# A change to a kernel

A Trainium2 kernel in raw Bass. Each change is traced through the code before it is run; then its result is given, and at the end why.

## The inputs

From the reference program:

~~~python
kernel_name = 'mk_early_fusion_d4_tok_img256_r4_585b4f'
~~~

The reference program's inputs, by name, type and shape:

~~~text
x: float32 [4, 1, 64, 64]
txt: float32 [4, 512, 64]
L0_tok_W: float32 [64, 64]
L0_tok_b: float32 [64]
L0_attn_qkv_w: float32 [64, 192]
L0_attn_qkv_b: float32 [192]
L0_attn_proj_w: float32 [64, 64]
L0_attn_proj_b: float32 [64]
L0_attn_ln1_g: float32 [64]
L0_attn_ln1_b: float32 [64]
L0_attn_w1: float32 [64, 256]
L0_attn_b1: float32 [256]
L0_attn_w2: float32 [256, 64]
L0_attn_b2: float32 [64]
L0_attn_ln2_g: float32 [64]
L0_attn_ln2_b: float32 [64]
L0_ffn_Wq_pk: float32 [64, 512]
L0_ffn_pk_keys: float32 [2, 64, 8, 32]
L0_ffn_Wq: float32 [64, 512]
L0_ffn_keys_table: float32 [32768, 64]
L0_ffn_values_table: float32 [32768, 64]
L0_ffn_Wo: float32 [512, 64]
L1_attn_u_w: float32 [192, 64]
L1_attn_u_b: float32 [192]
L1_attn_v_w: float32 [192, 64]
L1_attn_v_b: float32 [192]
L1_attn_o_w: float32 [64, 192]
L1_attn_o_b: float32 [64]
L1_attn_t_w: float32 [64, 64]
L1_attn_t_b: float32 [64]
L1_attn_pos_w: float32 [8, 1]
L1_attn_pos_b: float32 [8]
L1_attn_rpe_lw: float32 [3, 8, 8]
L1_attn_rpe_lb: float32 [3, 8]
L1_attn_out_w: float32 [192, 8]
L1_attn_out_b: float32 [192]
L1_ffn_ln1_w: float32 [64]
L1_ffn_ln2_w: float32 [64]
L1_ffn_wq: float32 [64, 64]
L1_ffn_wk: float32 [32, 64]
L1_ffn_wv: float32 [32, 64]
L1_ffn_wo: float32 [64, 64]
L1_ffn_router_w: float32 [8, 64]
L1_ffn_w1: float32 [8, 170, 64]
L1_ffn_w2: float32 [8, 64, 170]
L1_ffn_w3: float32 [8, 170, 64]
L2_attn_w_in: float32 [192, 64]
L2_attn_b_in: float32 [192]
L2_attn_w_out: float32 [64, 64]
L2_attn_b_out: float32 [64]
L2_attn_gate_w1: float32 [16, 64]
L2_attn_gate_b1: float32 [16]
L2_attn_gate_w2: float32 [1, 16]
L2_attn_gate_b2: float32 [1]
L2_ffn_w1s: float32 [255, 64]
L2_ffn_b1s: float32 [255]
L2_ffn_w2s: float32 [255, 64, 64]
L2_ffn_b2s: float32 [255, 64]
L3_attn_q_weight: float32 [64, 64]
L3_ffn_sW1: float32 [64, 64]
L3_ffn_sb1: float32 [64]
L3_ffn_sW2: float32 [64, 128]
L3_ffn_sb2: float32 [128]
L3_ffn_sW3: float32 [128, 64]
L3_ffn_sb3: float32 [64]
L3_ffn_eW1: float32 [4, 64, 128]
L3_ffn_eb1: float32 [4, 128]
L3_ffn_eW2: float32 [4, 128, 64]
L3_ffn_eb2: float32 [4, 64]
L3_ffn_eW3: float32 [4, 64, 64]
L3_ffn_eb3: float32 [4, 64]
L3_ffn_gW: float32 [64, 4]
L3_ffn_gb: float32 [4]
~~~

## The kernel

This version passes the check below. Parts that the changes do not touch are left out, as marked.

~~~python
from contextlib import ExitStack
import numpy as np
import concourse.bass as bass
from concourse import mybir
from concourse.alu_op_type import AluOpType as ALU
# ... lines 6 to 11 stand in the diff
B = 4
PATCHES = 64
TEXT = 512
SEQ = PATCHES + TEXT
D = 64
CH = 5
# ... lines 18 to 21 left out
BANK = 512
GROUPS = COLS // BANK
# ... lines 24 to 27 left out
        self.engine, self.semaphore, self.before, self.count = engine, semaphore, 0, 0
# ... lines 29 to 40 left out
        self.before, self.count, self.per_turn = turn * per_turn + self.outside, 0, per_turn
    def leave_loop(self, turns):
        assert self.count == self.per_turn, (self.count, self.per_turn)
        self.before, self.count = self.outside + turns * self.per_turn, 0
def wait_apart(engine, passed):
    engine.sem_inc(passed, 1)
class Stage:
# ... lines 48 to 52 left out
        self.stack = ExitStack()
# ... lines 54 to 61 left out
    def sb(self, name, shape, dtype=F32):
        return self.stack.enter_context(self.nc.sbuf_tensor(f"{self.name}_{name}", shape, dtype))
# ... lines 64 to 76 left out
def over(ap, n):
    return ap.unsqueeze(len(ap.shape)).to_broadcast([*ap.shape, n])
def rows_of(ap, n):
    return ap.unsqueeze(1).to_broadcast([ap.shape[0], n, *ap.shape[1:]])
def load_stage(nc, name, loads):
    with Stage(nc, name) as st:
        landed = st.sem("landed")
        with nc.Block() as block:
            @block.sync
            def _(sp):
                for to, of in loads:
                    sp.dma_start(to, of).then_inc(landed, 16)
                sp.wait_ge(landed, 16 * len(loads))
class Loads:
    def __init__(self, nc, st, name, loads):
        self.nc, self.total = nc, 16 * len(loads)
        self.landed = st.sem(name)
        with nc.Block() as block:
            @block.sync
            def _(sp):
                for to, of in loads:
                    sp.dma_start(to, of).then_inc(self.landed, 16)
# ... lines 99 to 103 left out
class LateLoads:
    def __init__(self, st, name, loads):
        self.loads, self.total, self.landed = loads, 16 * len(loads), st.sem(name)
    def issue(self, sp):
        for to, of in self.loads:
            sp.dma_start(to, of).then_inc(self.landed, 16)
# ... lines 110 to 153 left out
def norm_steps(nc, steps, dve, x, out, sq, stat, std_ready, var_ready, eps, use_mean=True, groups=None):
    width = x.shape[-1]
# ... lines 156 to 162 left out
    nc.vector.tensor_scalar(stat[:, 1, :], stat[:, 1, :], 1.0 / width, eps, ALU.mult, ALU.add).then_inc(var_ready, 1)
# ... lines 164 to 168 left out
        for lo in range(0, T, 4):
# ... lines 170 to 172 left out
def norm_stage(nc, core, name, src, eps=LN_EPS, use_mean=True, gain=None, shift=None, first=None,
               dst=None, turn=True, loads=(), prepare=None):
    dst = core.xn if dst is None else dst
    with Stage(nc, name) as st:
# ... lines 177 to 180 left out
        vec, var, std, var2, std2, ready, turned, drained, landed = (
            st.sem(n) for n in ("vector_steps", "var_ready", "std_ready", "var2_ready", "std2_ready",
                                "dst_ready", "turned", "drained", "rows_landed"))
        vecs = [v for v in (gain, shift) if v is not None]
        with nc.Block() as block:
# ... lines 186 to 194 left out
            def _(dve):
# ... lines 196 to 198 left out
                norm_steps(nc, steps, dve, (src if first is None else first)[:, :, :], dst[:, :, :], sq[:, :, :], stat,
                           std, var, eps, use_mean, None if vecs else lambda lo, hi: dve.sem_inc(ready, 1))
# ... lines 201 to 206 left out
            def _(act):
# ... lines 208 to 212 left out
                if turn:
                    for g in range(GROUPS):
                        act.wait_ge(turned, g + 1)
# ... lines 216 to 218 left out
            def _(pe):
                if turn:
                    for t in range(T):
# ... lines 222 to 225 left out
                        if t % 4 == 3:
                            last.then_inc(turned, 1)
def turn_stage(nc, core, name, jobs, tiles=T, loads=(), prepare=None):
    with Stage(nc, name) as st:
        turned, by_scalar, by_vector = st.sem("turned"), st.sem("drained_scalar"), st.sem("drained_vector")
        banks = [(job, g) for job in jobs for g in range((tiles + 3) // 4)]
        full = lambda g: min(4, tiles - 4 * g)
        with nc.Block() as block:
# ... lines 234 to 241 left out
            def _(pe):
                for n, ((_, width, src), g) in enumerate(banks):
# ... lines 244 to 248 left out
                    last.then_inc(turned, 1)
            @block.scalar
            def _(act):
                for n, ((dst, width, _), g) in enumerate(banks):
                    if n % 2 == 0:
                        act.wait_ge(turned, n + 1)
# ... lines 255 to 257 left out
            def _(dve):
                for n, ((dst, width, _), g) in enumerate(banks):
                    if n % 2 == 1:
                        dve.wait_ge(turned, n + 1)
                        nc.vector.tensor_copy(dst[0:width, g * BANK:g * BANK + full(g) * P], core.psum[0:width, n % 8, 0:full(g) * P]
                                              ).then_inc(by_vector, 1)
def product_stage(nc, core, name, terms, width, use, engine="vector", tiles=T, loads=None):
# ... lines 265 to 287 left out
def wide_product_stage(nc, core, name, outputs, use, engine="scalar", loads=None, beside=None):
    jobs = [(g, o) for g in range(GROUPS) for o in range(len(outputs))]
# ... lines 290 to 311 left out
def split_tokens_stage(nc, name, x, s12, s13):
    with Stage(nc, name) as st:
# ... lines 314 to 316 left out
        with nc.Block() as block:
# ... lines 318 to 327 left out
            def _(dve):
                dve.wait_ge(cast, 1)
                nc.vector.tensor_tensor(x, x, part1[:, :], ALU.subtract).then_inc(less, 1)
# ... lines 331 to 333 left out
def split_weights_stage(nc, name, source, s11, s22, s31, chunk):
    pieces, BUFFERS = source.shape[1] // chunk, 4
    with Stage(nc, name) as st:
# ... lines 337 to 339 left out
        with nc.Block() as block:
# ... lines 341 to 372 left out
            def _(dve):
                def third_part(i):
# ... lines 375 to 377 left out
                    nc.vector.tensor_tensor(s31[0:D, at], x[0:D, i % BUFFERS, :], s22[0:D, at], ALU.subtract).then_inc(third, 1)
# ... lines 379 to 385 left out
def add_stage(nc, core, name, *sums):
    with Stage(nc, name) as st:
        vec = st.sem("vector_steps")
# ... lines 389 to 394 left out
def linear_attention_stage(nc, core, I, norm):
    with Stage(nc, "lin") as st:
# ... lines 397 to 412 left out
        projected, copied, copied_v, vec, act_steps, norm_ready, root_ready, feats, turned, drained, consts = (
            st.sem(n) for n in ("projected", "copied", "copied_by_vector", "vector_steps", "scalar_steps", "norm_ready",
                                "root_ready", "features_ready", "turned", "drained", "consts"))
        ps = core.psum
        with nc.Block() as block:
            @block.gpsimd
            def _(pool):
                nc.gpsimd.memset(qkv[:, :, 3 * D:3 * D + 1], 1.0).then_inc(consts, 1)
                nc.gpsimd.memset(upper[:, :], 1.0).then_inc(consts, 1)
                pool.wait_ge(consts, 2)
# ... lines 423 to 425 left out
            def _(pe):
# ... lines 427 to 433 left out
                for part in range(2):
                    for t in range(T):
# ... lines 436 to 440 left out
                        if t % 4 == 3:
                            last.then_inc(turned, 1)
            @block.scalar
            def _(act):
# ... lines 445 to 453 left out
                for g in range(2 * GROUPS):
                    act.wait_ge(turned, g + 1)
# ... lines 456 to 458 left out
            def _(dve):
# ... lines 460 to 473 left out
                scale = stat[:, 2, :].rearrange("p (t s) -> p t s", s=2)
                nc.vector.tensor_tensor(view, view, over(scale, D), ALU.mult).then_inc(norm_ready, 1)
# ... lines 476 to 609 left out
            (slice(3 * P - LEAD, BANK), v[:, 3, :], p[:, 2, SEQ - 2 * P:BANK]),
            (slice(4 * P - LEAD, BANK), v[LEAD:P, 4, :], p[LEAD:P, 1, 0:LEAD]))
SCORE_ORDER = (4, 3, 2, 1, 0)
SCORE_BANKS = (6, 6, 7, 6, 7)
SCORE_FREE = (0, 1, 1, 2, 3)
KEYS = 64
# ... lines 616 to 621 stand in the diff
CHUNKS = KEYS // 2
GROUP_TILES = (2, 4, 4, 4, 4)
STRIPS = ((0, 1, 16), (1, 1, 8), (2, 1, 5), (3, 1, 4), (4, 1, 3), (5, 3, 2), (8, 8, 1))
PAIRED = sum(n * w for _, n, w in STRIPS)
STRIP_AT = [sum(n * w for _, n, w in STRIPS[:i]) for i in range(len(STRIPS))]
def dense_rows_stage(nc, core, I, norm, kept, later):
    with Stage(nc, "pk") as at:
        w_pk = at.sb("w_pk", [D, HEADS * D])
# ... lines 630 to 639 stand in the diff
        rest = at.sb("rest", [P, 2 * HEADS, KEYS])
        vals = at.sb("vals", [P, 2 * HEADS, TOP])
        ids = at.sb("ids", [P, 2 * HEADS, TOP], U32)
        idf = at.sb("idf", [P, 2, HEADS, TOP], BF16)
        cand = at.sb("cand", [P, HEADS, PAIRED])
        fvals = at.sb("fvals", [P, HEADS, TOP])
        depth = at.sb("depth", [P, HEADS, TOP])
        peaks = at.sb("peaks", [P, HEADS])
        sums = at.sb("sums", [P, 4, HEADS])
        logs = at.sb("logs", [P, 4, HEADS])
        count64 = at.sb("count64", [P, KEYS, TOP], BF16)
        ranked = at.sb("ranked", [P, TOP, P], BF16)
# ... lines 652 to 670 stand in the diff
        ps = core.psum
        GROUPS_OF = len(GROUP_TILES)
        first_tile = [sum(GROUP_TILES[:g]) for g in range(GROUPS_OF + 1)]
        jobs = [(g, h) for g in range(GROUPS_OF) for h in range(HEADS)]
        SLOT = 56
        PER_GROUP = HEADS * CHUNKS
# ... lines 677 to 686 left out
        width = lambda k: GROUP_TILES[jobs[k][0]] * P
        with nc.Block() as block:
            @block.sync
            def _(sp):
                def load(k):
                    if k >= 2:
                        sp.wait_ge(acc_done, CHUNKS * (k - 1))
                    sp.dma_start(kv[:, k % 2, :, :].rearrange("p c n -> p (c n)"), I["kv"][jobs[k][1]]
                                 ).then_inc(kv_landed[k % 2], 16)
                def pile(k):
                    g, h = jobs[k]
                    N, b = width(k), k % 2
                    sp.wait_ge(lo_made, k + 1)
                    sp.wait_ge(marks_copied, 2 * first_tile[g + 1])
                    if k >= 2:
                        sp.wait_ge(x_made, CHUNKS * (k - 1))
# ... lines 703 to 711 stand in the diff
                load(0)
                sp.wait_ge(spread_made, 1)
                load(1)
                pile(0)
                for k, (g, h) in enumerate(jobs):
                    if k + 1 < len(jobs):
                        pile(k + 1)
                    sp.wait_ge(acc_copied, k + 1)
                    sp.dma_start(kept[h, :, first_tile[g] * P:first_tile[g + 1] * P], made[:, k % 2, 0:width(k)]
                                 ).then_inc(stored[k % 2], 16)
                    if k + 2 < len(jobs):
                        load(k + 2)
                for s in range(2):
                    sp.wait_ge(stored[s], 16 * len(jobs) // 2)
            @block.gpsimd
            def _(pool):
                nc.gpsimd.iota(count64[:, :, :], [[1, KEYS], [0, TOP]], base=0, channel_multiplier=0,
                               allow_small_or_imprecise_dtypes=True).then_inc(consts, 1)
# ... lines 730 to 739 stand in the diff
                projects = [0]
                def project(t):
                    pe.wait_ge(left_made, turns[0])
                    for c in range(4):
                        last = nc.tensor.matmul(ps[:, 5, c * P:(c + 1) * P], w_pk[:, c * P:(c + 1) * P],
# ... lines 745 to 747 left out
                def sims(t):
                    pe.wait_ge(pk_copied, t + 1)
                    if t:
                        pe.wait_ge(marks_copied, 2 * t)
# ... lines 752 to 755 left out
                def mark(t, h):
# ... lines 757 to 759 left out
                    pe.wait_ge(onehots, HEADS * t + h + 1)
# ... lines 761 to 763 left out
                    last.then_inc(marks_made, 1)
                def turn(k):
                    g, h = jobs[k]
                    pe.wait_ge(normal, g + 1)
                    pe.wait_ge(pk_copied, projects[0])
                    if k:
                        pe.wait_ge(left_made, k)
                    for i in range(GROUP_TILES[g]):
                        last = nc.tensor.transpose(ps[:, 5, i * P:(i + 1) * P],
                                                   logits[:, g % 2, i, h, :, :].rearrange("p s n -> p (s n)"), core.ident[:, :])
                    last.then_inc(turned, 1)
                    turns[0] += 1
                def spread_chunk(n):
                    k, c = n // CHUNKS, n % CHUNKS
# ... lines 778 to 789 stand in the diff
                    if c == 0:
                        pe.wait_ge(kv_landed[k % 2], 16 * (k // 2 + 1))
                        if k:
                            pe.wait_ge(acc_copied, k)
                    pe.wait_ge(w_made, n + 1)
# ... lines 795 to 800 stand in the diff
                    sims(t)
                    for h in range(HEADS):
                        mark(t, h)
                turn(0)
                project(first_tile[1])
                sims(first_tile[1])
                total = len(jobs) * CHUNKS
                for n in range(total):
# ... lines 809 to 820 left out
                    k, c = n // CHUNKS, n % CHUNKS
                    if k + 1 < len(jobs) and c == turn_at(k):
# ... lines 823 to 826 left out
            def _(act):
# ... lines 828 to 833 left out
                def copy_sims(t):
                    act.wait_ge(sims_made, t + 1)
                    if t >= 2:
                        act.wait_ge(split, t - 1)
                    nc.scalar.activation(sim[:, t % 2, :, :], ps[:, 6:8, :].rearrange("p b (q n) -> p (b q) n", n=KEYS),
# ... lines 839 to 842 left out
                def log_sums(g):
                    n = GROUP_TILES[g]
                    act.wait_ge(summed, first_tile[g + 1])
                    nc.scalar.activation(logs[:, 0:n, :], sums[:, 0:n, :], ACT.Ln).then_inc(logged, 1)
                def copy_marks(t, side):
                    g = max(i for i in range(GROUPS_OF) if first_tile[i] <= t)
                    i = t - first_tile[g]
                    act.wait_ge(marks_made, HEADS * t + 4 * side + 4)
                    nc.scalar.activation(marks[:, g % 2, 4 * side:4 * side + 4, i * P:(i + 1) * P],
                                         ps[:, 6 + side, :].rearrange("p (h n) -> p h n", n=P), ACT.Copy
                                         ).then_inc(marks_copied, 1)
# ... lines 854 to 862 stand in the diff
                        act.wait_ge(stored[k % 2], 16 * (k // 2))
                    nc.scalar.activation(made[:, k % 2, 0:width(k)], ps[:, 4, 0:width(k)], ACT.Copy).then_inc(acc_copied, 1)
                for b in range(B):
                    last = nc.scalar.activation(xc[:, b * SEQ:(b + 1) * SEQ], core.xnT[0:D, b * PAD:b * PAD + SEQ], ACT.Copy)
                last.then_inc(xc_made, 1)
                for t in range(GROUP_TILES[0]):
                    copy_pk(t)
# ... lines 870 to 877 stand in the diff
                    exp_top(t)
                    copy_marks(t, 0)
# ... lines 880 to 886 stand in the diff
                    k, c = n // CHUNKS, n % CHUNKS
                    act.wait_ge(x_made, n + 1)
                    if n >= 2:
                        act.wait_ge(w_made, n - 1)
                    nc.scalar.activation(E[:, n % 2, 0:width(k)], ps[:, 2 + n % 2, 0:width(k)], ACT.Exp).then_inc(e_made, 1)
# ... lines 892 to 902 left out
                            log_sums(first_tile.index(t + 1) - 1)
                        for side in range(2):
                            if i == MARK_AT[4 * side + 3] + 1:
                                copy_marks(t, side)
                    if k + 1 < len(jobs):
# ... lines 908 to 914 stand in the diff
                steps = Steps(dve, vec)
                def choose(t):
                    g = max(i for i in range(GROUPS_OF) if first_tile[i] <= t)
                    X = sim[:, t % 2, :, :]
                    dve.wait_ge(sims_copied, t + 1)
                    if t:
                        dve.wait_ge(split, t)
                        steps.settle()
                    for lo, of in ((0, X), (8, rest)):
                        for q in range(2 * HEADS):
                            steps.add(nc.vector.max(vals[:, q, lo:lo + 8], of[:, q, :]))
# ... lines 926 to 928 left out
                        for q in range(2 * HEADS):
                            steps.add(nc.vector.max_index(ids[:, q, lo:lo + 8], vals[:, q, lo:lo + 8], of[:, q, :]))
                            if q % 4 == 3:
                                yield
                        if lo == 0:
                            for q in range(2 * HEADS):
                                steps.add(nc.vector.match_replace(rest[:, q, :], vals[:, q, 0:8], of[:, q, :], LOWEST))
# ... lines 936 to 938 left out
                    for (a, n, w), lo in zip(STRIPS, STRIP_AT):
# ... lines 940 to 961 left out
                    for (a, n, w), lo in zip(STRIPS, STRIP_AT):
                        of = cand[:, :, lo:lo + n * w].rearrange("p h (a b) -> p h a b", b=w)
# ... lines 964 to 971 left out
                    for h in range(HEADS):
                        if HEADS * t + h >= 2:
                            dve.wait_ge(marks_made, HEADS * t + h - 1)
                        steps.do(nc.vector.tensor_tensor(onehot[:, h % 2, :, :, :],
                                                         idf[:, :, h, :].unsqueeze(2).to_broadcast([P, 2, KEYS, TOP]),
                                                         count64[:, :, :].unsqueeze(1).to_broadcast([P, 2, KEYS, TOP]), ALU.is_equal))
                        yield
                        nc.vector.tensor_tensor(onehot[:, h % 2, 0, :, :], onehot[:, h % 2, 0, :, :],
                                                rows_of(depth16[:, h, :], KEYS), ALU.mult).then_inc(onehots, 1)
# ... lines 981 to 986 left out
                    if t == first_tile[g] and g >= 2:
                        dve.wait_ge(turned, HEADS * (g - 1))
                    L = logits[:, g % 2, :, :, :, :]
                    steps.add(nc.vector.tensor_tensor(L[:, i, :, 0, :], X[:, 0:HEADS, :], over(vals[:, 0:HEADS, 0], KEYS), ALU.subtract))
                    yield
                    nc.vector.tensor_tensor(L[:, i, :, 1, :], X[:, HEADS:, :], over(vals[:, HEADS:, 0], KEYS), ALU.subtract
                                            ).then_inc(split, 1)
                    yield
                    if t + 1 in first_tile:
# ... lines 996 to 1002 stand in the diff
                    dve.wait_ge(hi_made, k + 1)
                    if k:
                        dve.wait_ge(lo_made, k)
                    nc.vector.tensor_tensor(left[:, 0:width(k)], ps[:, 5, 0:width(k)], parts[:, k % 2, 0, 0:width(k)],
                                            ALU.subtract).then_inc(left_made, 1)
                dve.wait_ge(consts, 2)
# ... lines 1009 to 1015 left out
                for n in range(len(jobs) * CHUNKS):
                    k, c = n // CHUNKS, n % CHUNKS
                    dve.wait_ge(e_made, n + 1)
                    if n >= 3:
                        dve.wait_ge(acc_done, n - 2)
                    nc.vector.scalar_tensor_tensor(W[:, n % 3, 0:width(k)], ps[:, n % 2, 0:width(k)], TOP + 0.5,
                                                   E[:, n % 2, 0:width(k)], ALU.is_gt, ALU.mult).then_inc(w_made, 1)
# ... lines 1023 to 1038 left out
def memory_attention_stage(nc, core, w_q, w_o, kept, loads):
    heads = B * HEADS
    TERMS = HEADS // 2
    with Stage(nc, "peer_soft") as st:
# ... lines 1043 to 1047 left out
        kv = st.sb("kv", [P, 4, SEQ])
# ... lines 1049 to 1059 left out
        (consts, masks_set, mask_cast, stat_set, q_set, v_set, pieces_set, ones_set, peaks_set, outputs_set, q_made, q_copied, v_turned, v_copied, scored, peaked, pieced,
         peaks_turned, peaks_copied, st_made, exped, weighed, drawn, inverted, normed, projected, added, vec) = (
            st.sem(n) for n in ("consts", "masks_set", "mask_cast", "stat_set", "q_set", "v_set", "pieces_set", "ones_set",
# ... lines 1063 to 1065 left out
        ps = core.psum
# ... lines 1067 to 1069 left out
        width = [P * (c + 1) for c in range(CH - 1)] + [SEQ]
# ... lines 1071 to 1073 left out
        with nc.Block() as block:
            @block.sync
            def _(sp):
                for n in range(heads):
# ... lines 1078 to 1080 left out
                    sp.dma_start(kv[:, n % 4, :], kept[h, :, b * SEQ:(b + 1) * SEQ]).then_inc(fetched[n % 4], 16)
# ... lines 1082 to 1092 left out
            def _(pe):
# ... lines 1094 to 1147 left out
                def weigh(n, some):
                    parts = weighed_parts(v[:, n % 4, :, :], pT[:, n % 2, :, :])
# ... lines 1150 to 1216 left out
            def _(act):
                def copy_q(m):
# ... lines 1219 to 1221 left out
                    for u in range(2):
                        rows = slice(u * D, (u + 1) * D)
                        to = qT[0:D, (2 * m + u) % 4, :]
                        nc.scalar.activation(to[:, 0:BANK], ps[rows, 0, :], ACT.Copy, scale=0.125).then_inc(q_copied, 1)
# ... lines 1226 to 1261 left out
            def _(dve):
# ... lines 1263 to 1272 left out
                def piece(n):
# ... lines 1274 to 1278 left out
                    nc.vector.scalar_tensor_tensor(column(1), stat[:, n % 2, :], -1.0, column(0), ALU.mult, ALU.subtract).then_inc(pieced, 1)
# ... lines 1280 to 1346 left out
def root_stage(nc, core, name, x, sq, stat, scale, eps, ones=None):
    with Stage(nc, name) as st:
        vec, squared, rooted = st.sem("vector_steps"), st.sem("squared"), st.sem("rooted")
# ... lines 1350 to 1363 left out
def lag_network_stage(nc, core, lags, w_pos, w_mid, w_out, a):
    with Stage(nc, "rpe") as st:
# ... lines 1366 to 1368 left out
        made, squared, rooted, ready, vec, turned, turned_copied, copied, ones = (
            st.sem(n) for n in ("made", "squared", "rooted", "ready", "vector_steps", "turned", "turned_copied",
                                "copied", "ones"))
        ps, third = core.psum, SPAN // 3
        per = LAGS // 3
        rounds = RPE_LAYERS + 1
        with nc.Block() as block:
# ... lines 1376 to 1379 left out
            def _(pe):
                for r in range(rounds):
# ... lines 1382 to 1393 left out
                    last.then_inc(turned, 1)
# ... lines 1395 to 1420 left out
            def _(act):
                act.wait_ge(ones, 1)
                for r in range(rounds):
                    act.wait_ge(squared, r + 1)
                    nc.scalar.activation(stat[:, 1, :], stat[:, 0, :], ACT.Sqrt).then_inc(rooted, 1)
                    act.wait_ge(turned, r + 1)
                    nc.scalar.activation(act_in[0:RPE, :].rearrange("p (k n) -> p k n", k=3), ps[0:RPE, 1:4, 0:third], ACT.Copy
                                         ).then_inc(turned_copied, 1)
def toeplitz_stage(nc, core, I, norm):
    with Stage(nc, "tnn") as st:
# ... lines 1431 to 1440 left out
        with Stage(nc, "dft") as at:
# ... lines 1442 to 1519 left out
            jobs = [(c, pair) for c in range(CH) for pair in range(2)]
            inverted, gated = at.sem("inverted"), at.sem("gated")
            with nc.Block() as block:
                @block.tensor
                def _(pe):
                    for n, (c, pair) in enumerate(jobs):
# ... lines 1526 to 1528 left out
                        for k in range(2 * FCH):
                            f, part = k // 2, k % 2
# ... lines 1531 to 1568 left out
def top_two_stage(nc, core, name, scores, weight, experts, renorm, w, loads, split=None):
    E = experts
    batches = [(t0, min(t0 + 8, T)) for t0 in range(0, T, 8)]
    with Stage(nc, name) as st:
# ... lines 1573 to 1575 left out
        before = st.sb("before", [P, E, E])
        rank = st.sb("rank", [P, T, E])
        vec, made, shifted, exped, consts, cast, less = (
            st.sem(n) for n in ("vector_steps", "made", "shifted", "exped", "consts", "cast", "less"))
# ... lines 1580 to 1662 left out
HD = D // Q_HEADS
EXPERTS = 8
HIDDEN = 170
HALF = HIDDEN // 2
def gated_experts_stage(nc, core, weight, acc, products, w2, loads):
    with Stage(nc, "moe") as st:
        WIDE = EXPERTS * HIDDEN
        act1 = st.sb("act1", [HALF, 3, BANK])
        hid = st.sb("hid", [HALF, 4, BANK])
        part = st.sb("part", [P, 2, 4, D])
# ... lines 1673 to 1675 left out
        ps = core.psum
        U = 2 * EXPERTS
        with nc.Block() as block:
            @block.tensor
            def _(pe):
                pe.wait_ge(loads.landed, loads.total)
                with pe.Fori(0, GROUPS) as g:
                    def raise_(e):
                        for u in (2 * e, 2 * e + 1):
                            pe.wait_ge(gated, START + U * g + max(u - 2, 0))
                            wait_apart(pe, passed)
                            for which in range(2):
                                lo = which * WIDE + u * HALF
# ... lines 1689 to 1733 left out
PARTS = 6 * HD
Q_STRIDE = P
def rotary_attention_stage(nc, core, q_parts, k_parts, qkv, yT, w_out, mask, turned_mask, split_piece, loads):
    heads = B * Q_HEADS
    scale = HD ** -0.5
    with Stage(nc, "rot_soft") as st:
# ... lines 1740 to 1755 left out
        ps = core.psum
# ... lines 1757 to 1760 left out
        width = [P * (c + 1) for c in range(CH - 1)] + [SEQ]
        V_COPIES = 2 * Q_HEADS
        part = lambda of, t, h: of[:, t, h * Q_STRIDE:(h + 1) * Q_STRIDE]
        def fill_v(pool, b):
            column = lambda h: (slice(h * HD, (h + 1) * HD), slice(4 * D + h * HD, 4 * D + (h + 1) * HD))
            for h in range(Q_HEADS):
                at, of = column(h)
                nc.gpsimd.tensor_copy(v[:, b % 2, h, 0:CH - 1, at], qkv[:, b * CH:(b + 1) * CH - 1, of]).then_inc(v_copied, 1)
            pool.wait_ge(v_copied, V_COPIES * b + Q_HEADS)
            for h in range(Q_HEADS):
                at, of = column(h)
                nc.gpsimd.tensor_copy(v[LEAD:P, b % 2, h, CH - 1, at], qkv[0:TAIL, (b + 1) * CH - 1, of]).then_inc(v_copied, 1)
            pool.wait_ge(v_copied, V_COPIES * (b + 1))
        with nc.Block() as block:
# ... lines 1775 to 1790 left out
            def _(pe):
# ... lines 1792 to 1832 left out
                def weigh(n, some):
                    b, h = divmod(n, Q_HEADS)
                    parts = weighed_parts(v[:, b % 2, h, :, :], pT[:, n % 2, :, :])
# ... lines 1836 to 1972 left out
def rotary_front_stage(nc, core, w_in, cos, sin, qkv, q_parts, k_parts, loads):
    with Stage(nc, "rot_front") as st:
        part = [st.sb(f"part{k}", [P, T, 2 * D], BF16) for k in range(3)]
        rest = st.sb("rest", [P, T, 2 * D])
        made, copied, turned, rotated, first, less, second, third = (
            st.sem(n) for n in ("made", "copied", "turned", "rotated", "first", "less", "second", "third"))
        ps = core.psum
        of = lambda b: slice(b * CH, (b + 1) * CH)
# ... lines 1981 to 2063 left out
def rotary_experts_stage(nc, core, I, norm):
    with Stage(nc, "rot") as st:
# ... lines 2066 to 2068 left out
        WIDE = EXPERTS * HIDDEN
# ... lines 2070 to 2072 left out
        with Stage(nc, "rot_attn") as at:
            width = 5 * D
# ... lines 2075 to 2086 left out
            consts = at.sem("consts")
# ... lines 2088 to 2124 left out
def sparse_attention_stage(nc, core, I, norm):
    with Stage(nc, "sparse") as st:
# ... lines 2127 to 2148 left out
        consts = st.sem("consts")
# ... lines 2150 to 2177 left out
        ps = core.psum
        vec, dg, spread, rowed, picked, made, done = (
            st.sem(n) for n in ("vector_steps", "diag_ready", "spread", "rowed", "picked", "made", "done"))
# ... lines 2181 to 2348 left out
PAIR = 2 * CH - 1
DENSE = B // 2 * PAIR
def tree_stage(nc, core, I, norm):
    with Stage(nc, "tree") as st:
# ... lines 2353 to 2357 left out
        with Stage(nc, "path") as at:
# ... lines 2359 to 2366 left out
            with nc.Block() as block:
                @block.vector
                def _(dve):
                    for pair in range(2):
                        lo, of = pair * PAIR, pair * 2 * CH
# ... lines 2372 to 2381 left out
            vec, gelu, absed = (at.sem(n) for n in ("vector_steps", "gelu", "absed"))
            with nc.Block() as block:
                @block.vector
                def _(dve):
# ... lines 2386 to 2390 left out
                    for level in range(DEPTH):
                        lo, n = 2 ** level, 2 ** level
# ... lines 2393 to 2397 left out
                    for level in range(DEPTH + 1):
                        lo = 2 ** level
# ... lines 2400 to 2410 left out
def tree_sum_stage(nc, core, weight, on, gate, products, w_b):
    with Stage(nc, "leaf") as st:
# ... lines 2413 to 2421 left out
        fetched, masked, made, taken, turned, turned_copied, biased, scaled, vec, passed, added = (
            st.sem(n) for n in ("fetched", "masked", "made", "taken", "turned", "turned_copied", "biased", "scaled",
# ... lines 2424 to 2427 left out
        ps = core.psum
# ... lines 2429 to 2432 left out
        with nc.Block() as block:
            @block.tensor
            def _(pe):
# ... lines 2436 to 2442 left out
                def tile(t, before):
                    for n, c in enumerate(order):
# ... lines 2445 to 2452 left out
                        if n == 2 * BANKS:
# ... lines 2454 to 2458 left out
                            last.then_inc(turned, 1)
# ... lines 2460 to 2464 left out
            def _(act):
                with act.Fori(0, DENSE // 2) as j:
                    for u in range(2):
                        t = 2 * j + u
                        act.wait_ge(turned, START + t)
# ... lines 2470 to 2474 left out
                        act.wait_ge(turned, START + t + 1)
# ... lines 2476 to 2494 left out
            def _(dve):
# ... lines 2496 to 2534 left out
                for pair in range(2):
                    lo, at = pair * PAIR, pair * 2 * CH
# ... lines 2537 to 2562 left out
        ps = core.psum
# ... lines 2564 to 2620 left out
def relu_experts_stage(nc, core, I, norm):
    with Stage(nc, "mlp") as st:
        E = R_EXPERTS
# ... lines 2624 to 2631 left out
        part = st.sb("part", [P, 2, 4, D])
# ... lines 2633 to 2643 left out
        ps = core.psum
        N = E + 1
        with nc.Block() as block:
            @block.tensor
            def _(pe):
                with pe.Fori(0, GROUPS) as g:
                    cols = core.xnT[:, bass.ds(g * BANK, BANK)]
                    def first_layer(e):
                        pe.wait_ge(act1, START + N * g + max(e - 1, 0))
# ... lines 2653 to 2656 left out
                    def second_layer(e):
                        pe.wait_ge(act1, START + N * g + e + 1)
                        pe.wait_ge(act2, START + N * g + max(e - 1, 0))
# ... lines 2660 to 2665 left out
                    def third_layer(e):
                        pe.wait_ge(act2, START + N * g + e + 1)
                        pe.wait_ge(taken, START + N * g + max(e - 1, 0))
# ... lines 2669 to 2686 left out
            def _(act):
                with act.Fori(0, GROUPS) as g:
                    def first(e):
                        act.wait_ge(up1, START + N * g + e + 1)
                        act.wait_ge(up2, START + N * g + max(e - 1, 0))
# ... lines 2692 to 2696 left out
                    def second(e):
                        act.wait_ge(up2, START + N * g + e + 1)
                        act.wait_ge(down, START + N * g + max(e - 1, 0))
# ... lines 2700 to 2710 left out
            def _(dve):
                with dve.Fori(0, GROUPS) as g:
                    tiles = core.h[:, bass.ds(4 * g, 4), :]
                    for e in range(N):
                        n = N * g + e
                        dve.wait_ge(down, START + n + 1)
                        dve.wait_ge(added, START + N * g + max(e - 1, 0))
# ... lines 2718 to 2726 left out
                        nc.vector.tensor_tensor(tiles, tiles, part[:, e % 2, :, :], ALU.add).then_inc(added, 1)
# ... lines 2728 to 2742 left out
        sb = lambda name, shape: stack.enter_context(nc.sbuf_tensor(name, shape, F32))
# ... lines 2744 to 2757 left out
def transform_tables():
# ... lines 2759 to 2763 left out
    tables = {"cos": np.cos(angle), "sin": -np.sin(angle), "icos": twice * np.cos(back), "isin": -twice * np.sin(back)}
    return {"lags": np.stack([lag, np.ones_like(lag)]), **{k: v.astype(np.float32) for k, v in tables.items()}}
def rotary_weights(wq, wk, wv):
    q = wq.T.reshape(D, Q_HEADS, HD)
    k, v = (w.T.reshape(D, Q_HEADS // 2, HD).repeat(2, axis=1) for w in (wk, wv))
    swap = np.roll(np.arange(HD), HD // 2)
    return np.concatenate([q, k, q[:, :, swap], k[:, :, swap], v], axis=1).reshape(D, 5 * D)
def rotary_tables():
    frequency = 1.0 / 10000.0 ** (np.arange(0, HD, 2, dtype=np.float32) / HD)
    angle = np.outer(np.arange(PAD, dtype=np.float32), frequency)
    angle = np.concatenate([angle, angle], axis=-1)
    sign = np.where(np.arange(HD) < HD // 2, -1.0, 1.0)
    return {"rot_cos": np.cos(angle).astype(np.float32), "rot_sin": (np.sin(angle) * sign).astype(np.float32)}
def tree_weights(w1, b1, w2, b2):
    first = lambda a: np.concatenate([np.zeros_like(a[:1]), a], axis=0)
    w1, b1, w2, b2 = (first(a) for a in (w1, b1, w2, b2))
    return {"tree_w1": np.concatenate([w1.T, np.zeros_like(w1.T)], axis=0), "tree_b1": b1[None], "tree_w2": w2.transpose(1, 0, 2).reshape(D, NODES * D),
            "tree_b2": b2}
def pk_blocks(keys):
    k = keys.reshape(2, KEYS, 2, 4, D // 2)
    blocks = np.zeros((4, D // 2, 2, 2, 4, KEYS), keys.dtype)
    for h in range(4):
        blocks[h, :, :, :, h, :] = k[:, :, :, h, :].transpose(3, 0, 2, 1)
    return blocks.reshape(P, 4, 4 * KEYS)
def kv_chunks(table):
# ... lines 2789 to 2803 stand in the diff
    rows = lambda w, n=P: np.concatenate([w, np.zeros((n - w.shape[0], *w.shape[1:]), w.dtype)], axis=0)
    x = g["x"].reshape(B, 8, 8, 8, 8)
    return {
        "x_patches": x.transpose(2, 4, 0, 1, 3).reshape(D, B * PATCHES),
        "txt": g["txt"],
# ... lines 2809 to 2815 left out
        "uv_aug": rows(np.concatenate([join(g["L1_attn_u_w"].T, g["L1_attn_u_b"]), join(g["L1_attn_v_w"].T, g["L1_attn_v_b"])], axis=1)),
# ... lines 2817 to 2819 left out
        "rpe_aug": np.concatenate([g["L1_attn_rpe_lw"].transpose(2, 0, 1), g["L1_attn_rpe_lb"][None]], axis=0),
# ... lines 2821 to 2827 left out
        "moe_w13": np.concatenate([g[k].reshape(EXPERTS * HIDDEN, D).T for k in ("L1_ffn_w1", "L1_ffn_w3")], axis=1),
        "moe_w2": g["L1_ffn_w2"].transpose(0, 2, 1).reshape(EXPERTS * HIDDEN, D),
# ... lines 2830 to 2851 left out
    I = {k[3:]: nc.dram_tensor(k, v.shape, mybir.dt.from_np(v.dtype), kind="ExternalInput").ap() for k, v in arrays.items()}
# ... lines 2853 to 2855 left out
~~~

## The check

Each version is built for the chip and then run in the instruction-level simulator with its race detector on. The run must end, and the outputs must be finite and agree with the reference within bounds. A version can fail by a data race, a semaphore race, a deadlock, NaN or inf, wrong values, a read of memory that it has not written, or a refusal by the build. The simulator fills memory that was never written with NaN and refuses most reads of bytes that still belong to an earlier tile.

## Change 1, to the kernel above

~~~diff
--- before.py
+++ after.py
@@ -6,6 +6,7 @@
 F32 = mybir.dt.float32
 U32 = mybir.dt.uint32
 BF16 = mybir.dt.bfloat16
+F16 = mybir.dt.float16
 ACT = mybir.ActivationFunctionType
 AX = mybir.AxisListType
 P = 128
@@ -616,6 +617,10 @@
 HEADS = 8
 TOP = 16
 LOWEST = -3e38
+FLOOR = -30000.0
+LOW_SCALE = 4096.0
+PARTS = 2
+PILED = 2 * 4 * (PARTS + 1)
 PAIRS = HEADS // 2
 TOKENS = B * SEQ
 TILES = TOKENS // P
@@ -630,10 +635,10 @@
         keys = at.sb("keys", [P, 4, 4 * KEYS])
         kv = at.sb("kv", [P, 2, CHUNKS, P])
         loads = LateLoads(at, "landed", [(w_pk[:, :], I["w_pk"]), (keys[:, :, :], I["pk_blocks"]),
-                                         (kv[:, 1, 0:4, :].rearrange("p c n -> p (c n)"), I["spread"])])
+                                         (kv[:, 1, 0:2, :].rearrange("p c n -> p (c n)"), I["spread"])])
         norm(loads=(loads, later))
-        spread = at.sb("spread", [P, 2, 2, P], BF16)
-        stack = at.sb("stack", [P, 2, CHUNKS // 2, BANK], BF16)
+        spread = at.sb("spread", [P, 2, P], F16)
+        stack = at.sb("stack", [P, 2, CHUNKS // 2, BANK], F16)
         xc = at.sb("xc", [D, TOKENS])
         pkT = at.sb("pkT", [P, 4, P])
         sim = at.sb("sim", [P, 2, 2 * HEADS, KEYS])
@@ -652,19 +657,19 @@
         inverse = at.sb("inverse", [P, TOP])
         depth16 = at.sb("depth16", [P, HEADS, TOP], BF16)
         onehot = at.sb("onehot", [P, 2, 2, KEYS, TOP], BF16)
-        marks = at.sb("marks", [P, 2, HEADS, BANK], BF16)
+        marks = at.sb("marks", [P, 2, HEADS, BANK], F16)
         logits = at.sb("logits", [P, 2, 4, HEADS, 2, KEYS])
-        parts = at.sb("parts", [P, 2, 3, BANK], BF16)
+        parts = at.sb("parts", [P, 2, PARTS, BANK], F16)
         left = at.sb("left", [P, BANK])
         E = at.sb("E", [P, 2, BANK])
         W = at.sb("W", [P, 3, BANK])
         made = at.sb("made", [P, 2, BANK])
         (consts, spread_made, xc_made, ranked_made, pk_made, pk_copied, sims_made, sims_copied, shifted, exped, summed, logged,
-         onehots, marks_made, marks_copied, split, normal, turned, hi_made, left_made, mid_made, lo_made, x_made, e_made,
+         onehots, marks_made, marks_copied, split, normal, turned, hi_made, left_made, lo_made, stack_set, x_made, e_made,
          w_made, acc_done, acc_copied, vec) = (at.sem(n) for n in (
             "consts", "spread_made", "xc_made", "ranked_made", "pk_made", "pk_copied", "sims_made", "sims_copied", "shifted", "exped",
             "summed", "logged", "onehots_made", "marks_made", "marks_copied", "logits_made", "logits_normal", "logits_turned", "hi_made",
-            "left_made", "mid_made", "lo_made", "x_made", "e_made", "w_made", "acc_done", "acc_copied", "vector_steps"))
+            "left_made", "lo_made", "stack_set", "x_made", "e_made", "w_made", "acc_done", "acc_copied", "vector_steps"))
         kv_landed = [at.sem(f"kv_landed{s}") for s in range(2)]
         stored = [at.sem(f"stored{s}") for s in range(2)]
         piled = [at.sem(f"piled{s}") for s in range(2)]
@@ -703,9 +708,9 @@
                     for s in range(2):
                         for u in range(4):
                             lo = s * KEYS + 16 * u
-                            for j in range(4):
-                                of = parts[lo:lo + 16, b, j, 0:N] if j < 3 else marks[lo:lo + 16, g % 2, h, 0:N]
-                                at_row = s * KEYS + 16 * j
+                            for j in range(PARTS + 1):
+                                of = parts[lo:lo + 16, b, j, 0:N] if j < PARTS else marks[lo:lo + 16, g % 2, h, 0:N]
+                                at_row = s * 32 + 16 * j if j < PARTS else D + 16 * s
                                 slots = range(16)[4 * u:4 * u + 4] if s == 0 else range(16)[u::4]
                                 sp.dma_start(stack[at_row:at_row + 16, b, slots.start:slots.stop:slots.step, 0:N],
                                              rows_of(of, 4)).then_inc(piled[b], 16)
@@ -730,10 +735,7 @@
                 for r in range(TOP):
                     last = nc.gpsimd.memset(inverse[:, r:r + 1], 1.0 / (TOP - r))
                 last.then_inc(consts, 1)
-                for k in range(len(jobs)):
-                    pool.wait_ge(mid_made, k + 1)
-                    nc.gpsimd.tensor_tensor(parts[:, k % 2, 2, 0:width(k)], left[:, 0:width(k)],
-                                            parts[:, k % 2, 1, 0:width(k)], ALU.subtract).then_inc(lo_made, 1)
+                nc.gpsimd.memset(stack[D + 32:P, :, :, :].bitcast(F32), 0.0).then_inc(stack_set, 1)
             @block.tensor
             def _(pe):
                 turns = [0]
@@ -778,12 +780,12 @@
                     g, h = jobs[k]
                     N = width(k)
                     if c == 0:
-                        pe.wait_ge(piled[k % 2], 16 * 32 * (k // 2 + 1))
+                        pe.wait_ge(piled[k % 2], 16 * PILED * (k // 2 + 1))
                     if n >= 2:
                         pe.wait_ge(w_made, n - 1)
                     of = stack[:, k % 2, c // 2, 0:N]
-                    nc.tensor.matmul(ps[:, n % 2, 0:N], spread[:, 1, c % 2, :], of, start=True, stop=True)
-                    nc.tensor.matmul(ps[:, 2 + n % 2, 0:N], spread[:, 0, c % 2, :], of, start=True, stop=True).then_inc(x_made, 1)
+                    nc.tensor.matmul(ps[:, n % 2, 0:N], spread[D:P, c % 2, :], of[D:P], start=True, stop=True)
+                    nc.tensor.matmul(ps[:, 2 + n % 2, 0:N], spread[0:D, c % 2, :], of[0:D], start=True, stop=True).then_inc(x_made, 1)
                 def weigh_chunk(n):
                     k, c = n // CHUNKS, n % CHUNKS
                     N = width(k)
@@ -795,6 +797,7 @@
                     nc.tensor.matmul(ps[:, 4, 0:N], kv[:, k % 2, c, :], W[:, n % 3, 0:N],
                                      start=(c == 0), stop=(c == CHUNKS - 1)).then_inc(acc_done, 1)
                 pe.wait_ge(xc_made, 1)
+                pe.wait_ge(stack_set, 1)
                 pe.wait_ge(loads.landed, loads.total)
                 for t in range(GROUP_TILES[0]):
                     project(t)
@@ -854,9 +857,10 @@
                 def split_hi(k):
                     act.wait_ge(turned, k + 1)
                     nc.scalar.activation(parts[:, k % 2, 0, 0:width(k)], ps[:, 5, 0:width(k)], ACT.Copy).then_inc(hi_made, 1)
-                def split_mid(k):
+                def split_lo(k):
                     act.wait_ge(left_made, k + 1)
-                    nc.scalar.activation(parts[:, k % 2, 1, 0:width(k)], left[:, 0:width(k)], ACT.Copy).then_inc(mid_made, 1)
+                    nc.scalar.activation(parts[:, k % 2, 1, 0:width(k)], left[:, 0:width(k)], ACT.Copy, scale=LOW_SCALE
+                                         ).then_inc(lo_made, 1)
                 def copy_out(k):
                     act.wait_ge(acc_done, CHUNKS * (k + 1))
                     if k >= 2:
@@ -870,8 +874,7 @@
                     copy_sims(t)
                     if t == 0:
                         act.wait_ge(loads.landed, loads.total)
-                        nc.scalar.activation(spread[:, :, :, :], kv[:, 1, 0:4, :].rearrange("p (a w) n -> p a w n", w=2), ACT.Copy
-                                             ).then_inc(spread_made, 1)
+                        nc.scalar.activation(spread[:, :, :], kv[:, 1, 0:2, :], ACT.Copy).then_inc(spread_made, 1)
                         for r in range(TOP):
                             last = nc.scalar.activation(ranked[:, r, :], core.ident[:, :], ACT.Copy, scale=float(TOP - r))
                         last.then_inc(ranked_made, 1)
@@ -880,7 +883,7 @@
                     copy_marks(t, 1)
                 log_sums(0)
                 split_hi(0)
-                split_mid(0)
+                split_lo(0)
                 copy_pk(first_tile[1])
                 copy_sims(first_tile[1])
                 for n in range(len(jobs) * CHUNKS):
@@ -908,7 +911,7 @@
                         if c == turn_at(k) + 1:
                             split_hi(k + 1)
                         if c == turn_at(k) + 4:
-                            split_mid(k + 1)
+                            split_lo(k + 1)
                 copy_out(len(jobs) - 1)
             @block.vector
             def _(dve):
@@ -996,7 +999,9 @@
                         steps.settle()
                         dve.wait_ge(logged, g + 1)
                         for i in range(n):
-                            last = nc.vector.tensor_tensor(L[:, i, :, 0, :], L[:, i, :, 0, :], over(logs[:, i, :], KEYS), ALU.subtract)
+                            nc.vector.tensor_scalar(L[:, i, :, 1, :], L[:, i, :, 1, :], FLOOR, None, ALU.max)
+                            last = nc.vector.scalar_tensor_tensor(L[:, i, :, 0, :], L[:, i, :, 0, :], FLOOR, over(logs[:, i, :], KEYS),
+                                                                  ALU.max, ALU.subtract)
                             yield
                         last.then_inc(normal, 1)
                 def split_left(k):
@@ -2789,15 +2794,16 @@
     rows = table.reshape(HEADS, 4, 16, 4, 2, 8, 2 * D)
     return rows.transpose(0, 4 + 1, 2, 3, 1, 4, 6).reshape(HEADS, P, CHUNKS * 2 * D)
 def spread_table():
-    out = np.zeros((2, 4, 16, 2, 2, 8, 16), np.float32)
+    logits, marks = np.zeros((2, PARTS, 16, 2, 8, 16), np.float32), np.zeros((2, 2, 16, 2, 8, 16), np.float32)
     r = np.arange(16)
-    for w in range(2):
-        for i in range(8):
-            out[0, 0:3, 8 * w + i, 0, w, i, :] = 1.0
-            out[0, 3, 8 * w + i, 1, w, i, :] = 1.0
-            for j in range(4):
-                out[1, j, r, j // 3, w, i, r] = 1.0
-    return out.reshape(P, 4 * P)
+    for part, unit in enumerate((1.0, 1.0 / LOW_SCALE)):
+        for w in range(2):
+            for i in range(8):
+                logits[0, part, 8 * w + i, w, i, :] = unit
+                logits[1, part, r, w, i, r] = unit
+                marks[0, 0, 8 * w + i, w, i, :] = 1.0
+                marks[0, 1, r, w, i, r] = 1.0
+    return np.concatenate([logits.reshape(D, 2 * P), marks.reshape(D, 2 * P)], axis=0)
 def lay_out(a):
     g = {k: np.asarray(v) for k, v in a.items()}
     join = lambda w, b: np.concatenate([w, b.reshape(1, -1)], axis=0)
~~~

### Trace

1. The diff, in order.
   - `F16`, `FLOOR`, `LOW_SCALE`, `PARTS = 2` and `PILED = 24` are new constants.
   - The spread load now fills `kv[:, 1, 0:2, :]`. `spread` becomes `[P, 2, P]` F16, and `stack`, `marks` and `parts` become F16, with `parts` dropping from 3 slots to 2.
   - Semaphore `mid_made` goes and `stack_set` comes.
   - `pile` issues three DMAs per (s, u), with new destination rows.
   - Pool loses its `lo_made` loop and gains a memset of `stack` rows 96 to 127.
   - PE waits `16 * PILED`, its two spread matmuls split by rows into 64 and 64, and it waits `stack_set`.
   - ACT gets `split_lo`, which increments `lo_made`. The spread copy changes shape.
   - DVE clamps both halves of `logits` in the normalising loop.
   - `spread_table` is rebuilt.

2. Semaphore names. The left side now reads "... `hi_made, left_made, lo_made, stack_set, x_made` ..." and the strings read "hi_made", "left_made", "lo_made", "stack_set", "x_made" in the same places. Both lists have 28 entries. No printed line still names `mid_made` after the diff.

3. Table against stack rows. `pile` writes logits part j of side s at `s * 32 + 16 * j`: 0, 16, 32, 48. Marks go to `D + 16 * s`: 64 and 80. The table's `logits` has axes (2, PARTS, 16, ...), so row = 32s + 16·part + r, which matches. `marks[0, 0]` is rows 64 to 79 and `marks[0, 1]` rows 80 to 95; `marks[1]` stays zero for rows 96 to 127. The result is 128 by 256, which matches `kv[:, 1, 0:2, :]` of 2·128 columns.

4. Are stack rows 96 to 127 written before `of[D:P]` reads them? Zero weights times unwritten NaN would be NaN. Pool runs `nc.gpsimd.memset(stack[D + 32:P, :, :, :].bitcast(F32), 0.0).then_inc(stack_set, 1)`, covering 32 partitions, both slots, 16·512 F16 as 16·256 F32 each. PE has `pe.wait_ge(stack_set, 1)` before any matmul of the stage. No DMA touches rows 96 and up. SBUF is legal for GpSimd. This closes.

5. Counts of `piled`. Each `pile(k)` issues 2·4·3 = 24 DMAs of 16, so 384 into `piled[k % 2]`. At k = 0 the wait is 384; at k = 2, 768; at the last job, k = 39, the odd slot has had 20 piles and the wait is 384·20. They agree. `pile(k)` for k ≥ 2 waits `x_made` at `CHUNKS * (k - 1)`, so slot reuse follows the matmuls of job k-2.

6. Row tiles on PE. The first matmul contracts partitions 64 to 127 into bank n % 2, the second 0 to 63 into bank 2 + n % 2. Could different row tiles meet in one bank? They write different banks, and bank 4 belongs to `weigh_chunk`. Only the second matmul increments `x_made`; the Trainium skill's TensorE page states that matmuls start and end in program order, so the first is covered. Both operands of each matmul start at the same partition.

7. The lo chain. `split_left(k)` waits `hi_made` k+1 and, for k > 0, `lo_made` k, then writes `left`. `split_lo(k)` waits `left_made` k+1, reads `left`, writes `parts[:, k % 2, 1]` and increments `lo_made`. The only other reader of `left`, the Pool subtraction, is gone, so `lo_made` k frees it. `pile(k)` waits `lo_made` k+1; ACT made hi before lo. Overwriting `parts[(k+1) % 2]` during job k follows ACT's `x_made` wait, which PE gave only after `piled` for job k. As PE waited `piled` for job k-1's pile in the same way before job k-1's chunks, the DMA reads are over. No cycle: `lo_made` needs only `left_made`, which needs `hi_made` and the previous `lo_made`.

8. Spread and numbers. PE reads `spread` after `piled`, which SP starts after `sp.wait_ge(spread_made, 1)`. 1/4096 is 2^-12, normal in F16. For a logit near -30000 the F16 step is 16, the rounding residue at most 8, and 8·4096 = 32768 stays below 65504. Two parts give about 22 bits. Marks held BF16 before; small integers up to 16 are exact in F16. Wrong values are not indicated.

9. The normalising loop on DVE. The new line is `nc.vector.tensor_scalar(L[:, i, :, 1, :], L[:, i, :, 1, :], FLOOR, None, ALU.max)`. Formerly this loop touched only side 0. Who wrote side 1? The same engine, in `choose(t)`: `nc.vector.tensor_tensor(L[:, i, :, 1, :], ...).then_inc(split, 1)`. Side 0 is written by `steps.add(...)`, so it counts in `vec` and `steps.settle()` covers it. Side 1 counts in `split`, not in `vec`. Does any wait order it?

10. Group 0, tiles 0 and 1, run by hand. `choose(1)` begins with `dve.wait_ge(split, 1)`, so side 1 of tile 0 has landed. Late in `choose(1)`: side 0 of tile 1 (vec), side 1 of tile 1 (`split` goes to 2), then, as 2 is in `first_tile`, `steps.settle()`, `dve.wait_ge(logged, 1)`, and the loop with n = 2. For i = 0 the clamp reads tile 0, which is ordered. For i = 1 it reads and writes side 1 of tile 1. The first DVE wait for `split` of 2 stands at the start of `choose(2)`, which is too late.

11. Does `logged` carry the order instead? `log_sums(0)` on ACT waits `summed` at 2, and before it ACT waits `marks_made`, `sims_made` and, for t ≥ 2 only, `split`. For tiles 0 and 1 ACT waits on no `split`. `summed` is needed for sums of the exponentials, not for `L`; the increments fall in lines left out, but the printed order of the side-1 write, the `split` increment, `yield` and `settle` leaves nothing after the write that could feed back. So the i = 1 clamp has a read-after-write and a write-after-write on bytes with no wait between.

12. Does the engine's own order suffice? The Trainium skill's Vector page says the drain does not make a same-engine read-after-write safe and a semaphore is needed, though it also measured one intervening operation removing the stale read. Here two operations for i = 0 stand between, so silicon and values would likely come out right. The detector is another matter: the code waits on its own DVE steps for just such dependences, as in `steps.do` for `onehot` before the in-place multiply and in `dve.wait_ge(split, t)` at the next `choose`. In later groups, i = n - 1 has the same gap, though work interleaved at the yields could add an order by way of `w_made`.

13. The side-0 instruction. `scalar_tensor_tensor(out, in0, FLOOR, logs, max, subtract)` follows the argument order used for `W`; side 0 is settled and `logs` is behind `logged`. It closes.

14. Weighing. Layout, counts, the zeroed rows and the F16 range all close. What remains is the clamp of side 1 of a group's last tile, guarded by `settle` on the wrong semaphore. It is met first at group 0, before the chunks begin, on every schedule. Values should be right, so the forecast is a data race reported on `logits`; the doubt is whether the detector accepts DVE order with operations between.

Verdict before the run: it fails with a data race (chance of passing: 30 in 100).

### Result

The version was refused by the build.

~~~text
ValueError: cannot reshape array of size 786432 into shape (64,256)
  line 2857, in kernel: arrays = {f"in_{k}": np.ascontiguousarray(v) for k, v in lay_out(inputs).items()}
  line 2851, in lay_out: "spread": spread_table(),
  line 2806, in spread_table: return np.concatenate([logits.reshape(D, 2 * P), marks.reshape(D, 2 * P)], axis=0)
~~~

## Trying a fix

The array of 786432 elements is `logits` or `marks` in `spread_table`. `marks` has 2·2·16·2·8·16 = 16384, which fits (64, 256). With `PARTS` at 2 `logits` has as many; 786432 is 48 times that, so `PARTS` is 96 at the call. The change adds `PARTS = 2`, but the module later binds `PARTS = 6 * HD`, and functions read the last binding. `PILED` was computed earlier and stays 24. The buffer `parts` and both uses in `pile` would read 96 too. A repair has to give the split's count its own name at every use; the rotary count keeps `PARTS`, since left-out lines likely use it. Separately, steps 9 to 11 found the last tile's side 1 clamped before any wait on `split`, so that wait is added as well.

~~~diff
--- before.py
+++ after.py
@@ -620,6 +620,6 @@
 FLOOR = -30000.0
 LOW_SCALE = 4096.0
-PARTS = 2
-PILED = 2 * 4 * (PARTS + 1)
+LOGIT_PARTS = 2
+PILED = 2 * 4 * (LOGIT_PARTS + 1)
 PAIRS = HEADS // 2
 TOKENS = B * SEQ
@@ -660,5 +660,5 @@
         marks = at.sb("marks", [P, 2, HEADS, BANK], F16)
         logits = at.sb("logits", [P, 2, 4, HEADS, 2, KEYS])
-        parts = at.sb("parts", [P, 2, PARTS, BANK], F16)
+        parts = at.sb("parts", [P, 2, LOGIT_PARTS, BANK], F16)
         left = at.sb("left", [P, BANK])
         E = at.sb("E", [P, 2, BANK])
@@ -709,7 +709,7 @@
                         for u in range(4):
                             lo = s * KEYS + 16 * u
-                            for j in range(PARTS + 1):
-                                of = parts[lo:lo + 16, b, j, 0:N] if j < PARTS else marks[lo:lo + 16, g % 2, h, 0:N]
-                                at_row = s * 32 + 16 * j if j < PARTS else D + 16 * s
+                            for j in range(LOGIT_PARTS + 1):
+                                of = parts[lo:lo + 16, b, j, 0:N] if j < LOGIT_PARTS else marks[lo:lo + 16, g % 2, h, 0:N]
+                                at_row = s * 32 + 16 * j if j < LOGIT_PARTS else D + 16 * s
                                 slots = range(16)[4 * u:4 * u + 4] if s == 0 else range(16)[u::4]
                                 sp.dma_start(stack[at_row:at_row + 16, b, slots.start:slots.stop:slots.step, 0:N],
@@ -999,4 +999,5 @@
                         steps.settle()
                         dve.wait_ge(logged, g + 1)
+                        dve.wait_ge(split, t + 1)
                         for i in range(n):
                             nc.vector.tensor_scalar(L[:, i, :, 1, :], L[:, i, :, 1, :], FLOOR, None, ALU.max)
@@ -2795,5 +2796,5 @@
     return rows.transpose(0, 4 + 1, 2, 3, 1, 4, 6).reshape(HEADS, P, CHUNKS * 2 * D)
 def spread_table():
-    logits, marks = np.zeros((2, PARTS, 16, 2, 8, 16), np.float32), np.zeros((2, 2, 16, 2, 8, 16), np.float32)
+    logits, marks = np.zeros((2, LOGIT_PARTS, 16, 2, 8, 16), np.float32), np.zeros((2, 2, 16, 2, 8, 16), np.float32)
     r = np.arange(16)
     for part, unit in enumerate((1.0, 1.0 / LOW_SCALE)):
~~~

With `LOGIT_PARTS` at 2 both table halves are 64 by 256, `parts` has two slots, and `pile` issues the 24 DMAs that `PILED` counts. The wait for `split` of t + 1 asks for an increment that DVE has already issued in the same `choose(t)`, so it cannot deadlock, and it orders the clamp. The first build never reached the stage, so a hidden refusal, race or F16 rounding error is the remaining risk. A pass is likely. Chance of passing: 80 in 100.

The patched version failed with a data race.

~~~text
RaceCondition: Serialization hazard (Pool instruction with Q7 core 6 writing SBUF partitions 96-111 then Pool instruction with Q7 core 0 writing SBUF partitions 96-111): the earlier instruction is Pool instruction #35 and engine Pool is only synchronized with Pool instructions through #17 when the current instruction issues; two Q7 cores both reading, or both writing, the same 16 SBUF partitions at the same time can corrupt data and hang the Pool engine (seen on trn2 hardware). Make the Pool engine wait for the earlier instruction's completion before it issues the current one.
Earlier instruction:
I-2396 :  PL Memset out=[dt.float32@pk_inverse_set+15:[[16, 128], [1, 1]]] mode=Const constant=1065353216  update:S[pk_consts]++1
Current instruction:
I-2397 :  PL Memset out=[dt.float32@pk_stack_set+786432:[[8192, 32], [1, 8192]]] mode=Const constant=0  update:S[pk_stack_set]++1
~~~

### A second try, on top of the first

The first fault is gone: the arrays are built, and a second fault that it hid shows. The new Pool memset of `stack` starts at partition 96. The message's Q7 core 0 therefore writes partitions 96 to 111, while core 6 writes them for the last `inverse` memset, column 15, which starts at partition 0. That memset is Pool instruction #35, and Pool is synchronized only through #17. Nothing between the two makes Pool wait, and program order does not hold one core back for another. The change's memset line sets it off. Pool has to wait for the earlier memset's completion. That one carries `consts`, whose two increments are the iota's and its own, so a wait for 2 covers both. Widening the memset to start at 0 would overwrite rows that `pile` fills.

~~~diff
--- before.py
+++ after.py
@@ -736,4 +736,5 @@
                     last = nc.gpsimd.memset(inverse[:, r:r + 1], 1.0 / (TOP - r))
                 last.then_inc(consts, 1)
+                pool.wait_ge(consts, 2)
                 nc.gpsimd.memset(stack[D + 32:P, :, :, :].bitcast(F32), 0.0).then_inc(stack_set, 1)
             @block.tensor
~~~

Both `consts` increments come from Pool instructions issued before the wait, so it ends without another engine, and completion of #35 on all cores implies that the earlier column memsets are done. DVE's own wait for 2 is unchanged. The `stack` memset is the last Pool instruction of the block, so no successor in it can collide. The remaining risk is a later race in the job loop or an error in the two-part F16 logits, since neither has been shown to pass yet. Chance of passing: 82 in 100.

The patched version passed the check.

The pass confirms the new name and the Pool wait; the `split` wait was never tested alone. Not run on a chip. The patch cures both reported faults and keeps the change, giving up the overlap of the `stack` memset with the earlier Pool writes and, by the `split` wait, that of the clamps with DVE's last side-1 write. Try 1 says "both uses in `pile`"; there are three. Try 2 says that widening "would overwrite rows that `pile` fills"; those DMAs come after `stack_set`, through PE, `hi_made`, `left_made` and `lo_made`, so nothing would be lost.

## Why change 1 failed

Python looks up a global when a function runs, so each function reads the module's last binding; a module-level expression keeps the value of its moment. Before the change these lines used the literals 3 and 4, so the rotary constant could not reach them. Unrefused, `pile` would issue 2 · 4 · 97 = 776 DMAs, and `parts` would take 2 · 96 · 512 · 2 = 196608 bytes per partition (not run).

The second fault has another rule. A Pool compute instruction counts its Q7 cores from its operand's start partition, and the cores do not wait for one another between instructions. Two Pool writes with different starts can thus put two cores on the same 16 partitions, a hazard that is real on trn2. Before the change, the printed Pool instructions of this block all started at partition 0, so each core kept to its own partitions. The new one starts at 96 and needs a wait on the earlier one's completion.

On a chip. The build refuses this version, so no program exists and nothing reaches a chip.

The trace in hindsight. Step 1 went wrong first, in saying that `parts` drops from 3 slots to 2 and that `pile` issues three DMAs per (s, u). Step 3 gave the table "axes (2, PARTS, 16, ...)" and took `PARTS` as 2 from the new line. Step 5 made the same assumption in "2·4·3 = 24 DMAs", and step 4 made it in "No DMA touches rows 96 and up": with 96, `at_row = s * 32 + 16 * j` would run far past row 95. No step searched for a second assignment of the new name. The printed kernel shows `PARTS = 6 * HD`, directly before `Q_STRIDE = P`, which was enough to stop the pass before the run. Step 2 checked new names only among the semaphores.

Step 4 also closed the Pool memset too early. It checked that PE waits for it, but not the Pool instructions in front of it, and "SBUF is legal for GpSimd" does not settle which cores write rows 96 to 127. The printed `inverse` memsets, with no wait after them, showed the hazard. Step 14's claim that layout, counts and the zeroed rows "all close" is false.

The race of steps 9 to 12, on side 1 of a group's last tile, was never reported. The failing version was refused before any engine code was built, and both runs of patched code already held `dve.wait_ge(split, t + 1)`. The printed lines without it show no such order, though some lines around `summed` and `exp_top` are left out; no run shows whether the check would object.

To carry over. When a change adds a module-level constant that functions read, search the whole file for another assignment of that name: functions see the last one, while module-level expressions such as `PILED` keep the value of the moment. Then recompute each shape with the value the function will really see. For a new Pool instruction, compare the start partitions of its operands with those of the Pool instructions before and after it that no wait separates from it.
